# A change to a kernel

A Trainium2 kernel in raw Bass. Each change is traced through the code before it is run; then its result is given, and at the end why.

## The inputs

From the reference program:

~~~python
kernel_name = 'mk_seq_preln_d1_jaxref_r8_418462'
_drawn_inputs = setup_inputs
def setup_inputs(seed: int=0):
    np.random.seed(seed)
    _w = jnp.asarray
    def _L0_attn_setup():
        import jax, jax.numpy as jnp
        import numpy as np
        key = jax.random.key(seed)
        k1, k2, k3 = jax.random.split(key, 3)
        B, S, D, N = (2, 256, 128, 16)
        H = D // N
        x = jax.random.normal(k1, (B, S, D), dtype=jnp.float32)
        W_qkv = jax.random.normal(k2, (N, D, 3 * H), dtype=jnp.float32) / np.sqrt(D).astype(np.float32)
        W_out = jax.random.normal(k3, (N, H, D), dtype=jnp.float32) / np.sqrt(D).astype(np.float32)
        return {'x': x, 'W_qkv': W_qkv, 'W_out': W_out}
    _L0_attn_in = _L0_attn_setup()
    def _L0_ffn_setup():
        import jax, jax.numpy as jnp
        import numpy as np
        E, K = (8, 2)
        B, S, H, F = (2, 256, 128, 512)
        EPS = 1e-12
        def _expert_ffn(xf, Wi_e, bi_e, Wg_e, bg_e, Wo_e, bo_e, g_e, b_e):
            h = jax.nn.gelu(xf @ Wi_e + bi_e, approximate=False) * jax.nn.sigmoid(xf @ Wg_e + bg_e)
            r = xf + (h @ Wo_e + bo_e)
            mu = jnp.mean(r, axis=-1, keepdims=True)
            var = jnp.mean(jnp.square(r - mu), axis=-1, keepdims=True)
            return (r - mu) * jax.lax.rsqrt(var + EPS) * g_e + b_e
        key = jax.random.key(seed)
        ks = jax.random.split(key, 8)
        s = 0.02
        return {'x': jax.random.normal(ks[0], (B, S, H), jnp.float32), 'Wr': jax.random.normal(ks[1], (H, E), jnp.float32) * s, 'br': jnp.zeros((E,), jnp.float32), 'Wi': jax.random.normal(ks[2], (E, H, F), jnp.float32) * s, 'bi': jnp.zeros((E, F), jnp.float32), 'Wg': jax.random.normal(ks[3], (E, H, F), jnp.float32) * s, 'bg': jnp.zeros((E, F), jnp.float32), 'Wo': jax.random.normal(ks[4], (E, F, H), jnp.float32) * s, 'bo': jnp.zeros((E, H), jnp.float32), 'gamma': jnp.ones((E, H), jnp.float32), 'beta': jnp.zeros((E, H), jnp.float32)}
    _L0_ffn_in = _L0_ffn_setup()
    _d = {'L0_attn_x': _L0_attn_in['x'], 'L0_attn_W_qkv': _L0_attn_in['W_qkv'], 'L0_attn_W_out': _L0_attn_in['W_out'], 'L0_ffn_Wr': _L0_ffn_in['Wr'], 'L0_ffn_br': _L0_ffn_in['br'], 'L0_ffn_Wi': _L0_ffn_in['Wi'], 'L0_ffn_bi': _L0_ffn_in['bi'], 'L0_ffn_Wg': _L0_ffn_in['Wg'], 'L0_ffn_bg': _L0_ffn_in['bg'], 'L0_ffn_Wo': _L0_ffn_in['Wo'], 'L0_ffn_bo': _L0_ffn_in['bo'], 'L0_ffn_gamma': _L0_ffn_in['gamma'], 'L0_ffn_beta': _L0_ffn_in['beta']}
    _x0 = _d['L0_attn_x']
    _d['L0_attn_x'] = jax.random.normal(jax.random.fold_in(jax.random.key(seed), 1), (16, 512, 128), dtype=_x0.dtype)
    del _x0
    return _d
def setup_inputs(seed=0):
    import zlib
    import numpy as np
    out = dict(_drawn_inputs(seed))
    spreads = {'L0_ffn_br': (0.0, 0.1),
     'L0_ffn_bi': (0.0, 0.8),
     'L0_ffn_bg': (0.0, 0.8),
     'L0_ffn_bo': (0.0, 0.34),
     'L0_ffn_gamma': (1.0, 0.2),
     'L0_ffn_beta': (0.0, 0.1)}
    factors = {'L0_ffn_Wi': 5.908, 'L0_ffn_Wg': 8.0, 'L0_ffn_Wo': 5.387}
    for name, (base, spread) in spreads.items():
        noise = np.random.default_rng([zlib.crc32(name.encode()), seed]).standard_normal(out[name].shape)
        drawn = base * np.exp(spread * noise) if base else spread * noise
        out[name] = jnp.asarray(drawn.astype(out[name].dtype))
    for name, factor in factors.items():
        out[name] = (out[name] * factor).astype(out[name].dtype)
    return out
~~~

## The kernel

This version passes the check below. Parts that the changes do not touch are left out, as marked.

~~~python
import concourse.bass as bass
from concourse import mybir
from contextlib import ExitStack
def attention_and_routed_experts(nc, x, w_qkv, w_out, wr, br, wi, bi, wg, bg, wo, bo, gamma, beta, out,
                                 BATCHES=16):
    F32, F32R, BF16, I32 = mybir.dt.float32, mybir.dt.float32r, mybir.dt.bfloat16, mybir.dt.int32
    ALU, ACT, AX = mybir.AluOpType, mybir.ActivationFunctionType, mybir.AxisListType
    B, S, D = x.shape
    NH, _, HD3 = w_qkv.shape
    HD = HD3 // 3
    E, _, F = wi.shape
    P = 128
    NT = S // P
    G = 4
    NG = NH // G
# ... lines 16 to 21 left out
    with ctx:
        part = ctx
        def sb(name, shape, dt=F32):
            return part.enter_context(nc.sbuf_tensor(name, shape, dt))
# ... lines 26 to 29 left out
        x1_d = nc.dram_tensor("x1_scratch", (BATCHES * S, D), F32).ap()
        xn2_d = nc.dram_tensor("xn2_scratch", (BATCHES * S, D), F32).ap()
# ... lines 32 to 47 left out
        logits = sb("logits", [P, BATCHES * NT, E])
# ... lines 49 to 60 left out
        q_stack = sb("q_stack", [P, NG, S], F32R)
        k_stack = sb("k_stack", [P, NG, S], F32R)
# ... lines 63 to 89 left out
        x1_done = sem("x1_done")
# ... lines 91 to 95 left out
        q_stacked = [sem(f"q_stacked{g}") for g in range(NG)]
        k_stacked = [sem(f"k_stacked{g}") for g in range(NG)]
# ... lines 98 to 106 left out
        pv_read = sem("pv_read")
# ... lines 108 to 112 left out
        x1_stored = sem("x1_stored")
        xn2_stored = sem("xn2_stored")
# ... lines 115 to 119 left out
        def use(name, b):
            if isinstance(b, int) and b < 0:
                return HEAD.index(name) + 1
            order = MISC_LAST if isinstance(b, int) and b == BATCHES - 1 else MISC
# ... lines 124 to 139 left out
        def items(phase):
            a, bg_, pvg, _, order = phase
            for kind, k in order:
                if kind == "A" and a is None or kind in ("B", "mT") and bg_ is None \
                        or kind in ("PV", "OT") and pvg is None:
                    continue
                yield kind, k
        def passes(eng, body, n):
            if n > 1:
                with eng.Fori(0, n - 1) as b:
                    body(b, False)
            body(n - 1, True)
        def wait_apart(eng, sem_, value):
            if not isinstance(value, int):
                value = eng.to_reg(value)
                eng.wait_ge(consts, 1)
            eng.wait_ge(sem_, value)
        block = attention.enter_context(nc.Block())
        @block.sync
        def _(sp):
            qkv_v = w_qkv.rearrange("n d h -> d n h")
            for w, c in ((wq, 0), (wk, 1), (wv, 2)):
                sp.dma_start(w[:, :].rearrange("d (n h) -> d n h", h=HD),
                             qkv_v[:, :, c * HD:(c + 1) * HD]).then_inc(w_loaded, 16)
            sp.dma_start(wout[:, :], w_out.rearrange("n h d -> (n h) d")).then_inc(w_loaded, 16)
            sp.dma_start(wr_sb[:, :], wr).then_inc(w_loaded, 16)
            sp.dma_start(br_bc[:, :], br.rearrange("(a e) -> a e", a=1).broadcast_to([P, E])).then_inc(w_loaded, 16)
            def load_x(nb):
                if not (isinstance(nb, int) and nb == 0):
                    wait_apart(sp, ln1_done, nb)
                sp.dma_start(x_in[:, :, :], x[nb, :, :].rearrange("(i p) d -> p i d", p=P)).then_inc(x_loaded, 16)
            def stack(nb, first):
                for g in range(NG):
                    if g == 0:
                        wait_apart(sp, hi_done, 2 * nb + 2)
                        wait_apart(sp, lo_done, 2 * nb + 2)
                    if not first:
                        wait_apart(sp, st_written, (nb - 1) * (NG * NB_) + NB_ * (g + 1))
                        wait_apart(sp, kpad_done, (nb - 1) * NH + G * (g + 1))
                    sp.dma_start(q_stack[MROW:P, g, :].bitcast(F32), zeros[MROW:P, :]).then_inc(q_stacked[g], 16)
                    for c in range(TERMS):
                        rows = slice(32 * c, 32 * c + 32)
                        src = slice(32 * g, 32 * g + 32)
# ... lines 183 to 196 stand in the diff
            sp.wait_ge(consts, 1)
# ... lines 198 to 205 stand in the diff
            def c_(ins):
                nonlocal n
                n += 1
                ins.then_inc(const_a, 1)
                pool.wait_ge(const_a, n)
            c_(pool.memset(ident[:, :], 0.0))
            c_(pool.affine_select(out=ident[:, :], in_=ident[:, :], compare_op=ALU.not_equal, fill=1.0, base=0,
                                  pattern=[[-1, P]], channel_multiplier=1))
            c_(pool.tensor_copy(identb[:, :], ident[:, :]))
            c_(pool.memset(maskneg[:, :], 0.0))
            c_(pool.affine_select(out=maskneg[:, :], in_=maskneg[:, :], compare_op=ALU.is_ge, fill=MASK, base=0,
                                  pattern=[[-1, P]], channel_multiplier=1))
            c_(pool.memset(fold[:, :], 0.0))
            for half in (0, -P // 2):
                c_(pool.affine_select(out=fold[:, :], in_=fold[:, :], compare_op=ALU.not_equal, fill=1.0, base=half,
                                      pattern=[[-1, P // 2]], channel_multiplier=1))
            c_(pool.memset(ones_col[:, :], 1.0))
            c_(pool.memset(rowmask[:, :], 1.0))
            for c in range(TERMS):
                part = rowmask[32 * c:32 * c + 32, :]
                c_(pool.affine_select(out=part, in_=part, compare_op=ALU.is_ge, fill=0.0, base=0,
                                      pattern=[[-HD, G]], channel_multiplier=1))
# ... lines 228 to 241 left out
            def causal_zeros(b, g):
                for j in range(G):
                    wait_apart(pool, exp_done, b * (NG * NB_) + NB_ * g + 3 * (j + 1))
# ... lines 245 to 260 left out
            passes(pool, body, BATCHES)
        @block.tensor
        def _(pe):
# ... lines 264 to 282 left out
            def a_step(nb, g, s):
                i, pair = s // 2, s % 2
                n = nb * (NG * NA) + NA * g + s
# ... lines 286 to 289 left out
                if not (isinstance(nb, int) and nb == 0 and g == 0 and s < 2):
                    pe.wait_ge(sa_read, n - 1)
                width = max(2 * P, P * (i + 1))
                for h in range(2):
                    nc.tensor.matmul(sa[:, s % 2, h, 0:width], q_stack[:, g, i * P:(i + 1) * P],
                                     k_pad[:, G * g + 2 * pair + h, 0:width], start=True, stop=True)
                    last = nc.tensor.matmul(sa[:, s % 2, h, i * P:(i + 1) * P], identb[:, :], maskneg[:, :],
                                            start=False, stop=True, skip_group_check=True)
                last.then_inc(sa_written, 1)
            def b_step(b, g, t):
                j, part = t // 3, t % 3
                n = b * (NG * NB_) + NB_ * g + t
                if t == 0:
                    pe.wait_ge(act_sb, b * NG + g + 1)
                if g > 0 or t >= 2:
                    pe.wait_ge(exp_done, n - 1)
                h = G * g + j
                buf = st[:, t % 2, :]
                if part == 0:
                    mm = [(0, 0, 512)]
                elif part == 1:
                    mm = [(1, 0, 384)]
                else:
                    mm = [(3, 0, 256), (2, 256, 256)]
                for kk, at, w in mm:
                    last = nc.tensor.matmul(buf[:, at:at + w], k_pad[:, h, kk * P:(kk + 1) * P],
                                            q_stack[:, g, S - w:S], start=True, stop=True)
                last.then_inc(st_written, 1)
            def pv_part(b, g, kk):
# ... lines 319 to 326 stand in the diff
                                            probs[:, g % 2, j, PT_OFF[kk]:PT_OFF[kk] + w],
                                            start=(kk == 0), stop=True, skip_group_check=True)
                if kk == NT - 1:
                    last.then_inc(pv_written, 1)
            def body(b, last_pass):
                for phase in phases(last_pass):
                    a, bg_, pvg, with_prep, _ = phase
                    if with_prep:
                        prep(b)
                    for kind, k in items(phase):
                        if kind == "A":
                            a_step(b + 1 if a == 0 else b, a, k)
                        elif kind == "mT":
                            misc_free(f"mT{bg_}", b)
                            pe.wait_ge(sa_read, b * (NG * NA) + NA * (bg_ + 1))
                            for i in range(NT):
                                last = nc.tensor.transpose(misc[0:MROW + G, i * P:(i + 1) * P],
                                                           neg_max[:, bg_ % 2, i, :], ident[:, :])
                            last.then_inc(misc_written, 1)
                        elif kind == "B":
                            b_step(b, bg_, k)
                        elif kind == "PV":
                            pv_part(b, pvg, k)
                        elif kind == "V":
# ... lines 351 to 357 stand in the diff
                            last.then_inc(misc_written, 1)
                        elif kind == "RT":
                            misc_free("RT", b)
                            pe.wait_ge(om_done, (b + 1) * NG)
                            for h in range(HD):
                                last = nc.tensor.matmul(misc[:, h * (P // 2):(h + 1) * (P // 2)],
                                                        o_masked[:, h, :, :, :].rearrange("p n i c -> p (n i c)"),
                                                        fold[:, :], start=True, stop=True)
                            last.then_inc(misc_written, 1)
                        elif kind == "R2":
                            misc_free("R2", b)
                            for i in range(NT):
                                last = nc.tensor.transpose(misc[:, i * P:(i + 1) * P], attn_T[:, i * P:(i + 1) * P],
                                                           ident[:, :])
                            last.then_inc(misc_written, 1)
                        elif kind == "XT":
                            misc_free("XT", b)
                            pe.wait_ge(ln2_done, b + 1)
                            for i in range(NT):
                                last = nc.tensor.transpose(misc[:, i * P:(i + 1) * P], xn2[:, i, :], ident[:, :])
                            last.then_inc(misc_written, 1)
                        elif kind == "LG":
# ... lines 380 to 390 left out
            passes(pe, body, BATCHES)
        @block.scalar
        def _(act):
            act.wait_ge(consts, 1)
            def copy_misc(name, b, out_, in_, scale=1.0, extra=None):
                act.wait_ge(misc_written, use(name, b))
                ins = nc.scalar.activation(out_, in_, ACT.Copy, scale=scale)
                ins.then_inc(misc_read, 1)
                return ins
            def hi_part(name, b, out_, scale):
                act.wait_ge(misc_written, use(name, b))
                nc.scalar.activation(out_, misc[:, :], ACT.Copy, scale=scale).then_inc(hi_done, 1)
            def prep(b):
                copy_misc("xnT", b, xnT[:, :], misc[:, :])
                for c in range(NG):
                    if not (isinstance(b, int) and b < 0):
                        act.wait_ge(q_stacked[c], 16 * (TERMS + 1) * (b + 1))
                        act.wait_ge(k_stacked[c], 16 * TERMS * (b + 1))
                hi_part("Q", b, q_hi[:, :], SCALE)
                hi_part("K", b, k_hi[:, :], 1.0)
            def values(b):
                act.wait_ge(misc_written, use("V", b))
                if not (isinstance(b, int) and b < 0):
                    act.wait_ge(pv_written, (b + 1) * NG)
                nc.scalar.activation(v_aug[:, :, :, 0:HD],
                                     misc[:, :].rearrange("p (i n h) -> p i n h", i=NT, h=HD),
# ... lines 417 to 422 stand in the diff
                for phase in phases(last_pass):
                    a, bg_, pvg, with_prep, _ = phase
                    if with_prep:
                        prep(b)
                    for kind, k in items(phase):
                        if kind == "mT":
                            act.wait_ge(misc_written, use(f"mT{bg_}", b))
                            nc.scalar.activation(q_stack[MROW:MROW + G, bg_, :], misc[MROW:MROW + G, :],
                                                 ACT.Copy).then_inc(act_sb, 1)
                            act.wait_ge(act_sb, b * NG + bg_ + 1)
                            act.sem_inc(misc_read, 1)
                        elif kind == "B":
                            j, part = k // 3, k % 3
                            n = b * (NG * NB_) + NB_ * bg_ + k + 1
                            act.wait_ge(st_written, n)
                            if k == 0 and bg_ >= 2:
                                act.wait_ge(pv_written, b * NG + bg_ - 1)
                            lo, w, at = ((0, 512, 0), (512, 384, 0), (896, 384, 128))[part]
                            nc.scalar.activation(probs[:, bg_ % 2, j, lo:lo + w], st[:, k % 2, at:at + w],
                                                 ACT.Exp).then_inc(exp_done, 1)
                        elif kind == "PV" and k == NT - 1:
                            act.wait_ge(pv_written, b * NG + pvg + 1)
                            if pvg > 0:
                                act.wait_ge(misc_written, use(f"OT{pvg - 1}", b))
                            nc.scalar.activation(pv_sb[:, :], pv[:, :], ACT.Copy).then_inc(pv_read, 1)
# ... lines 448 to 456 left out
            passes(act, body, BATCHES)
        @block.vector
        def _(dve):
# ... lines 460 to 462 left out
            BEFORE, PER_PASS = 2, 2 + NG + 2
            done = [0]
            def link(ins, b, apart=False):
                done[0] += 1
                ins.then_inc(dve_chain, 1)
                if isinstance(b, int) and b < 0:
# ... lines 469 to 473 left out
            def layernorm(src, dst, st_, mv_, rs_, b, var_done, rstd_done, batch, ready):
# ... lines 475 to 482 left out
                for i in range(NT):
                    last = nc.vector.tensor_scalar(dst[:, i, :], src[:, i, :], mv_[:, i, 0:1], rs_[:, i:i + 1],
                                                   ALU.subtract, ALU.mult)
                last.then_inc(ready, 1)
            def prep(b):
                dve.wait_ge(x_loaded, 16 * (b + 2))
                layernorm(x_in, xn, stats, mv, rstd, b, var1_done, rstd1_done, b + 1, ln1_done)
                for c in range(NG):
                    if not (isinstance(b, int) and b < 0):
                        dve.wait_ge(q_stacked[c], 16 * (TERMS + 1) * (b + 1))
                        dve.wait_ge(k_stacked[c], 16 * TERMS * (b + 1))
                for name, hi, lo, scale, k in (("Q", q_hi, q_lo, SCALE, 1), ("K", k_hi, k_lo, 1.0, 2)):
                    dve.wait_ge(hi_done, 2 * (b + 1) + k)
                    nc.vector.scalar_tensor_tensor(lo[:, :], misc[:, :], scale, hi[:, :].bitcast(F32),
                                                   ALU.mult, ALU.subtract).then_inc(lo_done, 1)
                    dve.wait_ge(lo_done, 2 * (b + 1) + k)
                    dve.sem_inc(misc_read, 1)
            def pad_keys(nb, g, first):
                dve.wait_ge(k_stacked[g], 16 * TERMS * (nb + 1))
                if not first:
                    dve.wait_ge(st_written, (nb - 1) * (NG * NB_) + NB_ * (g + 1))
                for j in range(G):
                    nc.vector.tensor_scalar(k_pad[:, G * g + j, :], k_stack[:, g, :].bitcast(F32), rowmask[:, j:j + 1],
                                       None, ALU.mult).then_inc(kpad_done, 1)
            def reduce_step(nb, g, s):
                i, pair = s // 2, s % 2
                n = nb * (NG * NA) + NA * g + s + 1
# ... lines 510 to 519 left out
            def body(b, last_pass):
                done[0] = 0
                k_ = [0]
                for phase in phases(last_pass):
                    a, bg_, pvg, with_prep, _ = phase
# ... lines 525 to 530 left out
                    if pvg == 3 and not last_pass:
                        pad_keys(b + 1, 1, False)
                    for kind, k in items(phase):
                        if kind == "A":
                            nb = b + 1 if a == 0 else b
                            if k == 0:
                                if a >= 2:
                                    dve.wait_ge(misc_written, use(f"mT{a - 2}", b))
                                elif a == 0:
                                    dve.wait_ge(misc_written, use("mT2", b))
                            reduce_step(nb, a, k)
                        elif kind == "OT":
                            dve.wait_ge(misc_written, use(f"OT{pvg}", b))
                            ot = misc[:, :].rearrange("p (i j c) -> p i j c", i=NT, j=G)
                            link(nc.vector.reciprocal(rden[:, :, :], ot[:, :, :, HD]), b)
                            if pvg == 0 and (not isinstance(b, int) or b > 0):
                                dve.wait_ge(misc_written, use("RT", b - 1))
                            for c in range(2):
                                half = slice(c * (P // 2), (c + 1) * (P // 2))
                                dst = o_masked[half, :, G * pvg:G * pvg + G, :, c].rearrange("p h j i -> p i j h")
                                last = nc.vector.tensor_tensor(
                                    dst, ot[half, :, :, 0:HD],
                                    rden[half, :, :].unsqueeze(3).broadcast_to([P // 2, NT, G, HD]), ALU.mult)
                            last.then_inc(om_done, 1)
                            dve.wait_ge(om_done, b * NG + pvg + 1)
                            dve.sem_inc(misc_read, 1)
                        elif kind == "R2":
# ... lines 558 to 568 stand in the diff
                            dve.wait_ge(misc_written, use("LG", b))
                            nc.vector.tensor_tensor(logits[:, bass.ds(b * NT, NT), :],
                                                    misc[:, 0:NT * E].rearrange("p (i e) -> p i e", i=NT),
                                                    br_bc[:, :].unsqueeze(1).broadcast_to([P, NT, E]),
                                                    ALU.add).then_inc(logits_done, 1)
                            dve.wait_ge(logits_done, b + 1)
                            dve.sem_inc(misc_read, 1)
                assert last_pass or done[0] == PER_PASS, done
            passes(dve, body, BATCHES)
        attention.close()
        part = ctx
        TT = BATCHES * NT
        NTOK = TT * P
        UNROLL = 8
# ... lines 583 to 588 stand in the diff
        wo_sb = sb("wo_sb", [P, E * FC * D])
        stage = sb("stage", [P, 4, F])
        b_all = sb("b_all", [P, F])
        b_rest = sb("b_rest", [P, F])
        b_part = sb("b_part", [P, 3, F], BF16)
        b_stack = sb("b_stack", [P, F], BF16)
        b_sel = sb("b_sel", [P, 2 * E * P], BF16)
        bo_bc = sb("bo_bc", [P, E * D])
        gamma_bc = sb("gamma_bc", [P, E * D])
        beta_bc = sb("beta_bc", [P, E * D])
        upper = sb("upper", [P, P], BF16)
        onesb = sb("onesb", [P, P], BF16)
        iota_e = sb("iota_e", [P, E])
        iota_p = sb("iota_p", [P, P])
        iota_s = sb("iota_s", [P, TILES])
        iota_t = sb("iota_t", [P, TT])
        value = sb("value", [P, TT, 2])
        slot_id = sb("slot_id", [P, TILES])
# ... lines 607 to 614 stand in the diff
        iota_i = sb("iota_i", [P, max(2 * TT, TILES, P)], I32)
        shifted = sb("shifted", [P, TT, E])
        ex = sb("ex", [P, TT, E])
        pr = sb("pr", [P, TT, E])
        pr2 = sb("pr2", [P, TT, E])
        tmp = sb("tmp", [P, TT, E])
        oh = [sb(f"oh{c}", [P, TT, E]) for c in range(2)]
        chosen = sb("chosen", [P, TT, E], BF16)
        mx = sb("mx", [P, TT])
        sm = sb("sm", [P, TT])
        pm = sb("pm", [P, TT, 2])
        first = sb("first", [P, TT])
        tot = sb("tot", [P, E, TT])
        cum = sb("cum", [P, E, TT])
        cmp_ = sb("cmp_", [P, E, TT])
        one_t = sb("one_t", [P, E * TT])
        slot = sb("slot", [P, E, TT])
        count = sb("count", [P, E])
        start = sb("start", [P, E])
        ntile = sb("ntile", [P, E])
        tend = sb("tend", [P, E])
        base = sb("base", [P, E])
# ... lines 637 to 639 left out
        cmp_s = sb("cmp_s", [P, TILES, E])
        exp_f = sb("exp_f", [P, TILES])
        tab_f = sb("tab_f", [P, 3, TILES])
        tab_i = sb("tab_i", [P, TILES], I32)
        counts_ps = pb("counts_ps", [P, 2, TT * E])
        table_ps = pb("table_ps", [P, TILES])
# ... lines 646 to 658 left out
        onehot_done = sem("onehot_done")
        onehot_used = sem("onehot_used")
# ... lines 661 to 664 left out
        def _(sp):
            for k in range(2 * E):
                m, e = k // E, k % E
                if k >= 4:
                    sp.wait_ge(w_lo_done, k - 3)
                sp.dma_start(stage[:, k % 4, :], (wi, wg)[m][e, :, :]).then_inc(stage_loaded[k % 4], 16)
                if k == 3:
                    sp.wait_ge(bias_done, 1)
                    for c in range(3):
                        sp.dma_start(b_all[32 * c:32 * c + E, :], bi).then_inc(bias_loaded, 16)
                        sp.dma_start(b_all[32 * c + E:32 * c + 2 * E, :], bg).then_inc(bias_loaded, 16)
            for e in range(E):
                sp.dma_start(wo_sb[:, e * FC * D:(e + 1) * FC * D].rearrange("p (c d) -> p c d", c=FC),
                             wo[e, :, :].rearrange("(c p) d -> p c d", p=P)).then_inc(ffn_loaded, 16)
            for dst, src in ((bo_bc, bo), (gamma_bc, gamma), (beta_bc, beta)):
                sp.dma_start(dst[:, :], src.rearrange("e d -> (e d)").rearrange("(a n) -> a n", a=1)
                             .broadcast_to([P, E * D])).then_inc(ffn_loaded, 16)
            sp.wait_ge(ffn_loaded, 16 * (E + 3))
        @block.gpsimd
        def _(pool):
# ... lines 685 to 690 left out
            def iota(dst, width, step, base_, mult):
                c_(pool.iota(iota_i[:, 0:width], pattern=[[step, width]], base=base_, channel_multiplier=mult))
# ... lines 693 to 700 left out
            iota(iota_p[:, :], P, 1, 0, 0)
            iota(iota_s[:, :], TILES, 1, 0, 0)
            c_(pool.iota(iota_i[:, 0:2 * TT], pattern=[[2 * P, TT], [1, 2]], base=1, channel_multiplier=2))
            c_(pool.tensor_copy(value[:, :, :].rearrange("p t c -> p (t c)"), iota_i[:, 0:2 * TT]))
            iota(slot_id[:, :], TILES, P, 2 * NTOK + 1, 1)
            c_(pool.memset(b_sel[:, :], 0.0))
            for c in range(3):
                rows = b_sel[32 * c:32 * c + 32, :].rearrange("r (m q) -> r m q", q=P)
                c_(pool.affine_select(out=rows, in_=rows, compare_op=ALU.not_equal, fill=1.0, base=0,
                                      pattern=[[-1, 2 * E], [0, P]], channel_multiplier=1))
            c_(pool.memset(b_stack[:, :], 0.0))
            pool.memset(iota_i[:, 0:1], 0).then_inc(r_ready, 1)
        @block.scalar
        def _(act):
            act.wait_ge(shifted_done, 1)
            nc.scalar.activation(ex[:, :, :], shifted[:, :, :], ACT.Exp).then_inc(exp_ready, 1)
            for k in range(2 * E):
                m, e = k // E, k % E
                act.wait_ge(stage_loaded[k % 4], 16 * (k // 4 + 1))
                nc.scalar.activation(w_hi[m][:, e * F:(e + 1) * F], stage[:, k % 4, :],
                                     ACT.Copy).then_inc(w_hi_done, 1)
        @block.tensor
        def _(pe):
            pe.wait_ge(r_ready, 1)
            pe.wait_ge(chosen_done, 1)
            rhs = chosen[:, :, :].rearrange("p t e -> p (t e)")
            nc.tensor.matmul(counts_ps[:, 0, :], upper[:, :], rhs, start=True, stop=True)
            nc.tensor.matmul(counts_ps[:, 1, :], onesb[:, :], rhs, start=True, stop=True).then_inc(counts_done, 1)
# ... lines 729 to 737 stand in the diff
        def _(dve):
            V = nc.vector
            n = 0
            def link(ins):
                nonlocal n
                n += 1
                ins.then_inc(r_chain, 1)
                dve.wait_ge(r_chain, n)
            def low_part(k):
                m, e = k // E, k % E
                dve.wait_ge(w_hi_done, k + 1)
                V.tensor_tensor(w_lo[m][:, e * F:(e + 1) * F], stage[:, k % 4, :],
                                w_hi[m][:, e * F:(e + 1) * F].bitcast(F32), ALU.subtract).then_inc(w_lo_done, 1)
            def over_e(ap):
                return ap.unsqueeze(2).broadcast_to([P, TT, E])
            ie = iota_e[:, :].unsqueeze(1).broadcast_to([P, TT, E])
            V.memset(b_all[:, :], 0.0).then_inc(bias_done, 1)
            link(V.tensor_reduce(mx[:, :], logits[:, :, :], AX.X, ALU.max))
            V.tensor_tensor(shifted[:, :, :], logits[:, :, :], over_e(mx[:, :]), ALU.subtract).then_inc(shifted_done, 1)
            dve.wait_ge(r_ready, 1)
            dve.wait_ge(exp_ready, 1)
            link(V.tensor_reduce(sm[:, :], ex[:, :, :], AX.X, ALU.add))
            link(V.reciprocal(sm[:, :], sm[:, :]))
            link(V.tensor_tensor(pr[:, :, :], ex[:, :, :], over_e(sm[:, :]), ALU.mult))
            src = pr
            for c in range(2):
                link(V.tensor_reduce(pm[:, :, c], src[:, :, :], AX.X, ALU.max))
                link(V.tensor_tensor(tmp[:, :, :], src[:, :, :], over_e(pm[:, :, c]), ALU.is_lt))
                link(V.scalar_tensor_tensor(tmp[:, :, :], tmp[:, :, :], BIG, ie, ALU.mult, ALU.add))
                link(V.tensor_reduce(first[:, :], tmp[:, :, :], AX.X, ALU.min))
                link(V.tensor_tensor(oh[c][:, :, :], ie, over_e(first[:, :]), ALU.is_equal))
                if c == 0:
                    link(V.scalar_tensor_tensor(pr2[:, :, :], oh[0][:, :, :], -2.0, pr[:, :, :], ALU.mult, ALU.add))
# ... lines 771 to 774 left out
            V.tensor_tensor(weight[:, :, :], pm[:, :, :], sm[:, :].unsqueeze(2).broadcast_to([P, TT, 2]), ALU.mult)
# ... lines 776 to 780 left out
            link(V.tensor_tensor_scan(cum[:, :, :].rearrange(flat), one_t[:, :], tot[:, :, :].rearrange(flat), 0.0,
                                      ALU.mult, ALU.add))
# ... lines 783 to 785 left out
            link(V.tensor_tensor(cmp_[:, :, :], count[:, :].unsqueeze(2).broadcast_to([P, E, TT]),
                                 iota_t[:, :].unsqueeze(1).broadcast_to([P, E, TT]), ALU.is_gt))
            link(V.tensor_reduce(ntile[:, :], cmp_[:, :, :], AX.X, ALU.add))
            link(V.tensor_tensor_scan(tend[:, :], one_t[:, 0:E], ntile[:, :], 0.0, ALU.mult, ALU.add))
            link(V.tensor_tensor(base[:, :], tend[:, :], ntile[:, :], ALU.subtract))
            link(V.scalar_tensor_tensor(base[:, :], base[:, :], float(P), start[:, :], ALU.mult, ALU.subtract))
            link(V.tensor_tensor(slot[:, :, :], cum[:, :, :], tot[:, :, :], ALU.subtract))
            link(V.tensor_tensor(slot[:, :, :], slot[:, :, :], base[:, :].unsqueeze(2).broadcast_to([P, E, TT]),
                                 ALU.add))
            link(V.tensor_tensor(slot[:, :, :], slot[:, :, :], within, ALU.add))
            for c in range(2):
                link(V.tensor_tensor(tmp[:, :, :], oh[c][:, :, :], slot[:, :, :].rearrange("p e t -> p t e"), ALU.mult))
                link(V.tensor_reduce(slot2[:, :, c], tmp[:, :, :], AX.X, ALU.add))
            link(V.tensor_copy(slot_i[:, :, :], slot2[:, :, :]))
            link(V.tensor_single_scalar(part_i[:, :, :], slot_i[:, :, :], P - 1, ALU.bitwise_and))
            link(V.tensor_copy(row_f[:, :], part_i[:, :, :].rearrange("p t c -> p (t c)")))
            link(V.tensor_single_scalar(part_i[:, :, :], slot_i[:, :, :], P.bit_length() - 1, ALU.logical_shift_right))
            link(V.tensor_copy(tile_f[:, :], part_i[:, :, :].rearrange("p t c -> p (t c)")))
            link(V.tensor_tensor(cmp_s[:, :, :], iota_s[:, :].unsqueeze(2).broadcast_to([P, TILES, E]),
                                 tend[:, :].unsqueeze(1).broadcast_to([P, TILES, E]), ALU.is_ge))
            link(V.tensor_reduce(exp_f[:, :], cmp_s[:, :, :], AX.X, ALU.add))
            link(V.tensor_scalar(exp_f[:, :], exp_f[:, :], float(E - 1), None, ALU.min))
            link(V.tensor_copy(expert[:, :], exp_f[:, :]))
# ... lines 809 to 822 stand in the diff
            link(V.tensor_copy(b_part[:, 0, :], b_all[:, :]))
            link(V.tensor_tensor(b_rest[:, :], b_all[:, :], b_part[:, 0, :], ALU.subtract))
            link(V.tensor_copy(b_part[:, 1, :], b_rest[:, :]))
            link(V.tensor_tensor(b_all[:, :], b_rest[:, :], b_part[:, 1, :], ALU.subtract))
# ... lines 827 to 833 stand in the diff
            link(V.tensor_scalar(tab_f[:, 0, :], tab_f[:, 0, :], 1.0, None, ALU.subtract))
            link(V.tensor_tensor(tab_f[:, 1, :], tab_f[:, 0, :], tab_f[:, 1, :], ALU.add))
            link(V.tensor_copy(table[:, :, 1], tab_f[:, 1, :]))
            link(V.tensor_scalar(tab_f[:, 2, :], tab_f[:, 0, :], 0.0, None, ALU.max))
            link(V.tensor_copy(tab_i[:, :], tab_f[:, 2, :]))
            V.tensor_single_scalar(table[:, :, 0], tab_i[:, :], 1, ALU.logical_shift_right).then_inc(table_done, 1)
            dve.wait_ge(table_done, 1)
        route.close()
        part = ctx
        NX, NR = 8, 4
        idx = sb("idx", [P, NX, 2], I32)
        xg = sb("xg", [P, NX, D])
        xg_hi = sb("xg_hi", [P, 2, P], F32R)
        xg_lo = sb("xg_lo", [P, 2, P], F32R)
        gelu = sb("gelu", [P, 2, F])
        gate = sb("gate", [P, 2, F])
        hid = sb("hid", [P, 2, F])
        hidT = sb("hidT", [P, 2, F])
        xb = sb("xb", [P, 2, D])
        res = sb("res", [P, NR, D])
        st6 = sb("st6", [P, 2, 6])
        mean_var = sb("mean_var", [P, NR, 2])
        inv_dev = sb("inv_dev", [P, NR])
# ... lines 857 to 877 left out
        def rounds(s, u, n):
            return 16 * (s // n + 1) if isinstance(s, int) else (s - u % n) * (16 // n) + 16
        def stages(eng, stage_fns):
            most = max(lag for lag, _ in stage_fns)
            def step(s, u):
                for lag, fn in stage_fns:
                    if isinstance(s, int) and not 0 <= s - lag < TILES:
# ... lines 885 to 890 left out
            full = TILES // UNROLL - (1 if peel_last else 0)
            if full > 1:
                with eng.Fori(1, full) as k:
                    for u in range(UNROLL):
                        step(k * UNROLL + u, u)
            for s in range(max(full, 1) * UNROLL, TILES + most):
                step(s, s % UNROLL)
        @block.gpsimd
        def _(pool):
            def gather(s, u):
                if not (isinstance(s, int) and s < NX):
                    pool.wait_ge(res_done, s - (NX - 1))
                    pool.wait_ge(scattered[u % NR], rounds(s, u, NR) - 32)
                pool.tensor_copy(idx[:, u, :], table[:, bass.ds(s, 1), :].rearrange("p a c -> p (a c)"))\
                    .then_inc(idx_done, 1)
                wait_apart(pool, idx_done, s + 1)
                pool.indirect_dma_start(xg[:, u, :], None, xn2_d[0:NTOK, :],
                                        bass.IndirectOffsetOnAxis(idx[:, u, 0:1], 0)).then_inc(gathered[u], 16)
# ... lines 909 to 913 left out
            def scatter(s, u):
                wait_apart(pool, z_done, s + 1)
                pool.indirect_dma_start(y2_d, bass.IndirectOffsetOnAxis(idx[:, u, 1:2], 0), z[:, u % NR, :], None)\
                    .then_inc(scattered[u % NR], 16)
            stages(pool, [(3, deviation), (4, scatter), (-3, gather)])
            for r in range(NR):
                pool.wait_ge(scattered[r], 16 * (TILES // NR))
        @block.tensor
        def _(pe):
            def transpose_x(s, u):
                pe.wait_ge(gathered[u], rounds(s, u, NX))
                if not (isinstance(s, int) and s < 1):
                    pe.wait_ge(xlo_done, s)
                nc.tensor.transpose(xt_ps[:, :], xg[:, u, :], ident[:, :]).then_inc(xt_written, 1)
            def up(s, u):
                b2 = u % 2
                e = nc.tensor.value_load(expert[0:1, bass.ds(s, 1)], min_val=0, max_val=E - 1)
                pe.wait_ge(xlo_done, s + 1)
                pe.wait_ge(xhi_done, s + 1)
                if not (isinstance(s, int) and s < 2):
                    pe.wait_ge(gate_done, s - 1)
                for m, dst in ((0, up_i), (1, up_g)):
                    nc.tensor.matmul(dst[:, b2, :], b_sel[:, bass.ds(e * P + m * E * P, P)], b_stack[:, :],
                                     start=True, stop=False)
                    hi = w_hi[m][:, bass.ds(e * F, F)]
                    lo = w_lo[m][:, bass.ds(e * F, F)]
# ... lines 940 to 943 left out
            def down(s, u):
                e = nc.tensor.value_load(expert[0:1, bass.ds(s, 1)], min_val=0, max_val=E - 1)
                pe.wait_ge(hidT_done, s + 1)
                if not (isinstance(s, int) and s < 1):
                    pe.wait_ge(res_done, s)
                for c in range(FC):
                    last = nc.tensor.matmul(y_ps[:, :], hidT[:, u % 2, c * P:(c + 1) * P],
                                            wo_sb[:, bass.ds(e * (FC * D) + c * D, D)],
                                            start=(c == 0), stop=(c == FC - 1))
                last.then_inc(y_written, 1)
            def transpose_h(s, u):
                pe.wait_ge(hid_done, s + 1)
                if not (isinstance(s, int) and s < 1):
# ... lines 957 to 963 left out
        def _(act):
            def activations(s, u):
                act.wait_ge(up_written, s + 1)
                if not (isinstance(s, int) and s < 2):
# ... lines 968 to 971 left out
            def evacuate_h(s, u):
                act.wait_ge(ht_written, s + 1)
                if not (isinstance(s, int) and s < 2):
                    act.wait_ge(y_written, s - 1)
                nc.scalar.activation(hidT[:, u % 2, :], ht_ps[:, :], ACT.Copy, scale=0.5).then_inc(hidT_done, 1)
            def high_x(s, u):
                act.wait_ge(xt_written, s + 1)
                if not (isinstance(s, int) and s < 2):
# ... lines 980 to 983 left out
        def _(dve):
            V = nc.vector
            def product(s, u):
                dve.wait_ge(gelu_done, s + 1)
                dve.wait_ge(gate_done, s + 1)
                if not (isinstance(s, int) and s < 2):
                    dve.wait_ge(ht_written, s - 1)
                V.scalar_tensor_tensor(hid[:, u % 2, :], gate[:, u % 2, :], 1.0, gelu[:, u % 2, :], ALU.add,
                                       ALU.mult).then_inc(hid_done, 1)
            def low_x(s, u):
                dve.wait_ge(xhi_done, s + 1)
                if not (isinstance(s, int) and s < 2):
# ... lines 996 to 998 left out
            def add_bias(s, u):
                e = nc.vector.value_load(expert[0:1, bass.ds(s, 1)], min_val=0, max_val=E - 1)
                dve.wait_ge(gathered[u], rounds(s, u, NX))
                V.tensor_tensor(xb[:, u % 2, :], xg[:, u, :], bo_bc[:, bass.ds(e * D, D)], ALU.add)\
# ... lines 1003 to 1017 left out
            def normalise(s, u):
                r = u % NR
                dve.wait_ge(dev_done, s + 1)
                if not (isinstance(s, int) and s < NR):
                    dve.wait_ge(scattered[r], rounds(s, u, NR) - 16)
                V.tensor_scalar(z[:, r, :], res[:, r, :], mean_var[:, r, 0:1], inv_dev[:, r:r + 1], ALU.subtract,
                                ALU.mult).then_inc(z_chain, 1)
            def scale(s, u):
                e_of[0] = nc.vector.value_load(expert[0:1, bass.ds(s, 1)], min_val=0, max_val=E - 1)
                dve.wait_ge(z_chain, 2 * s + 1)
                V.tensor_tensor(z[:, u % NR, :], z[:, u % NR, :], gamma_bc[:, bass.ds(e_of[0] * D, D)],
                                ALU.mult).then_inc(z_chain, 1)
            def shift(s, u):
                dve.wait_ge(z_chain, 2 * s + 2)
                V.tensor_tensor(z[:, u % NR, :], z[:, u % NR, :], beta_bc[:, bass.ds(e_of[0] * D, D)],
# ... lines 1033 to 1040 left out
        def _(sp):
            x1_v = x1_d.rearrange("(g i p) d -> g p i d", p=P, i=NT)
            y2_v = y2_d[0:2 * NTOK, :].rearrange("(g i p c) d -> g p i (c d)", p=P, i=NT, c=2)
            def load(g, u):
                sp.dma_start(y1[:, u, :, :], x1_v[g, :, :, :]).then_inc(comb_loaded[u], 16)
                sp.dma_start(y2[:, u, :, :], y2_v[g, :, :, :]).then_inc(comb_loaded[u], 16)
            out_v = out.rearrange("b (i p) d -> b p i d", p=P)
            def store(g, u):
                sp.wait_ge(comb_done, g + 1)
                sp.dma_start(out_v[g, :, :, :], acc[:, u, :, :]).then_inc(out_stored[u], 16)
# ... lines 1051 to 1056 left out
            for u in range(2):
                sp.wait_ge(out_stored[u], 16 * (GROUPS // 2))
        @block2.vector
        def _(dve):
            V = nc.vector
            for g in range(GROUPS):
# ... lines 1063 to 1066 left out
                for i in range(NT):
                    t = g * NT + i
                    last = V.scalar_tensor_tensor(acc[:, u, i, :], y2[:, u, i, 0:D], weight[:, t, 0:1],
                                                  y1[:, u, i, :], ALU.mult, ALU.add)
                last.then_inc(c_chain, 1)
                dve.wait_ge(c_chain, g + 1)
                for i in range(NT):
                    t = g * NT + i
                    last = V.scalar_tensor_tensor(acc[:, u, i, :], y2[:, u, i, D:2 * D], weight[:, t, 1:2],
                                                  acc[:, u, i, :], ALU.mult, ALU.add)
# ... lines 1077 to 1095 left out
~~~

## The check

Each version is built for the chip and then run in the instruction-level simulator with its race detector on. The run must end, and the outputs must be finite and agree with the reference within bounds. A version can fail by a data race, a semaphore race, a deadlock, NaN or inf, wrong values, a read of memory that it has not written, or a refusal by the build. The simulator fills memory that was never written with NaN and refuses most reads of bytes that still belong to an earlier tile.

## Change 1, to the kernel above

~~~diff
--- before.py
+++ after.py
@@ -183,14 +183,14 @@
                         sp.dma_start(q_stack[rows, g, :].bitcast(F32), (q_hi, q_lo, q_hi)[c][src, :].bitcast(F32)).then_inc(q_stacked[g], 16)
                         sp.dma_start(k_stack[rows, g, :].bitcast(F32), (k_hi, k_hi, k_lo)[c][src, :].bitcast(F32)).then_inc(k_stacked[g], 16)
             def body(b, last):
-                wait_apart(sp, x1_done, b)
+                wait_apart(sp, x1_done, b + 1)
                 sp.dma_start(x_res[:, :, :], x[b, :, :].rearrange("(i p) d -> p i d", p=P)).then_inc(xres_loaded, 16)
                 if not last:
                     load_x(b + 1)
                     stack(b + 1, False)
                 rows = x1_d.rearrange("(b i p) d -> b p i d", p=P, i=NT)
                 rows2 = xn2_d.rearrange("(b i p) d -> b p i d", p=P, i=NT)
-                wait_apart(sp, x1_done, b + 1)
+                wait_apart(sp, x1_done, b + 2)
                 sp.dma_start(rows[b, :, :, :], x1[:, :, :]).then_inc(x1_stored, 16)
                 wait_apart(sp, ln2_done, b + 1)
                 sp.dma_start(rows2[b, :, :, :], xn2[:, :, :]).then_inc(xn2_stored, 16)
@@ -198,8 +198,8 @@
             load_x(0)
             stack(0, True)
             passes(sp, body, BATCHES)
-            sp.wait_ge(x1_stored, 16 * BATCHES)
-            sp.wait_ge(xn2_stored, 16 * BATCHES)
+            sp.wait_ge(x1_stored, 16 * BATCHES + 1)
+            sp.wait_ge(xn2_stored, 16 * BATCHES + 1)
         @block.gpsimd
         def _(pool):
             n = 0
@@ -319,8 +319,7 @@
                 if kk == 0:
                     pe.wait_ge(masked, b * (NG * NB_) + NB_ * (g + 1))
                     pe.wait_ge(vaug_done, b + 1)
-                    if not (isinstance(b, int) and b == 0 and g == 0):
-                        pe.wait_ge(pv_read, b * NG + g)
+                    pe.wait_ge(pv_read, b * NG + g + 1)
                 for j in range(G):
                     w = S - kk * P
                     last = nc.tensor.matmul(pv[32 * j:32 * j + 32, kk * P:S], v_aug[:, kk, G * g + j, :],
@@ -351,7 +350,7 @@
                             values(b)
                         elif kind == "OT":
                             misc_free(f"OT{pvg}", b)
-                            pe.wait_ge(pv_read, b * NG + pvg + 1)
+                            pe.wait_ge(pv_read, b * NG + pvg + 2)
                             for i in range(NT):
                                 last = nc.tensor.transpose(misc[:, i * P:(i + 1) * P], pv_sb[:, i * P:(i + 1) * P],
                                                            ident[:, :])
@@ -417,6 +416,10 @@
                                      ACT.Copy).then_inc(vaug_done, 1)
                 act.wait_ge(vaug_done, b + 2)
                 act.sem_inc(misc_read, 1)
+            act.sem_inc(pv_read, 1)
+            act.sem_inc(x1_done, 1)
+            act.sem_inc(x1_stored, 1)
+            act.sem_inc(xn2_stored, 1)
             prep(-1)
             values(-1)
             def body(b, last_pass):
@@ -558,11 +561,11 @@
                             dve.wait_ge(misc_written, use("R2", b))
                             dve.wait_ge(xres_loaded, 16 * (b + 1))
                             if not isinstance(b, int) or b > 0:
-                                dve.wait_ge(x1_stored, 16 * b)
-                                dve.wait_ge(xn2_stored, 16 * b)
+                                dve.wait_ge(x1_stored, 16 * b + 1)
+                                dve.wait_ge(xn2_stored, 16 * b + 1)
                             nc.vector.tensor_tensor(x1[:, :, :], misc[:, :].rearrange("p (i d) -> p i d", i=NT),
                                                     x_res[:, :, :], ALU.add).then_inc(x1_done, 1)
-                            dve.wait_ge(x1_done, b + 1)
+                            dve.wait_ge(x1_done, b + 2)
                             dve.sem_inc(misc_read, 1)
                             layernorm(x1, xn2, stats2, mv2, rstd2, b, var2_done, rstd2_done, b, ln2_done)
                         elif kind == "LG":
@@ -583,6 +586,7 @@
         TILES = -(-(2 * TT + E - 1) // UNROLL) * UNROLL
         FC = F // P
         BIG = 2.0 * E
+        OH = 4
         y2_d = nc.dram_tensor("y2_scratch", (2 * NTOK + TILES * P, D), F32).ap()
         w_hi = [sb(n, [P, E * F], F32R) for n in ("wi_hi", "wg_hi")]
         w_lo = [sb(n, [P, E * F], F32R) for n in ("wi_lo", "wg_lo")]
@@ -607,8 +611,8 @@
         weight = sb("weight", [P, TT, 2])
         row_f = sb("row_f", [P, TT * 2])
         tile_f = sb("tile_f", [P, TT * 2])
-        one_r = sb("one_r", [P, 2, P])
-        one_s = sb("one_s", [P, 2, TILES])
+        one_r = sb("one_r", [P, OH, P])
+        one_s = sb("one_s", [P, OH, TILES])
         table = sb("table", [P, TILES, 2], I32)
         expert = sb("expert", [P, TILES], I32)
         route = part = ExitStack()
@@ -729,9 +733,10 @@
             pe.wait_ge(table_zero, 1)
             nc.tensor.matmul(table_ps[:, :], one_r[:, 0, :], one_s[:, 0, :], start=True, stop=True)\
                 .then_inc(onehot_used, 1)
-            with pe.Fori(0, TT) as t:
-                for c in range(2):
-                    pe.wait_ge(onehot_done, 2 * t + (c + 1))
+            pe.sem_inc(onehot_used, OH)
+            with pe.Fori(0, 2 * TT // OH) as t:
+                for c in range(OH):
+                    pe.wait_ge(onehot_done, OH * t + (c + 1))
                     nc.tensor.matmul(table_ps[:, :], one_r[:, c, :], one_s[:, c, :], start=False, stop=True,
                                      skip_group_check=True).then_inc(onehot_used, 1)
         @block.vector
@@ -809,14 +814,13 @@
             link(V.memset(one_r[:, 0, :], 0.0))
             V.memset(one_s[:, 0, :], 0.0).then_inc(table_zero, 1)
             vals = value[:, :, :].rearrange("p t c -> p (t c)")
-            dve.wait_ge(onehot_used, 1)
-            with dve.Fori(0, TT) as t:
-                for c in range(2):
-                    dve.wait_ge(onehot_used, 2 * t + c)
-                    V.tensor_scalar(one_r[:, c, :], iota_p[:, :], row_f[:, bass.ds(2 * t + c, 1)], None,
+            with dve.Fori(0, 2 * TT // OH) as t:
+                for c in range(OH):
+                    dve.wait_ge(onehot_used, OH * t + c + 1)
+                    V.tensor_scalar(one_r[:, c, :], iota_p[:, :], row_f[:, bass.ds(OH * t + c, 1)], None,
                                     ALU.is_equal)
-                    V.tensor_scalar(one_s[:, c, :], iota_s[:, :], tile_f[:, bass.ds(2 * t + c, 1)],
-                                    vals[:, bass.ds(2 * t + c, 1)], ALU.is_equal, ALU.mult).then_inc(onehot_done, 1)
+                    V.tensor_scalar(one_s[:, c, :], iota_s[:, :], tile_f[:, bass.ds(OH * t + c, 1)],
+                                    vals[:, bass.ds(OH * t + c, 1)], ALU.is_equal, ALU.mult).then_inc(onehot_done, 1)
             for k in range(2 * E):
                 low_part(k)
             dve.wait_ge(bias_loaded, 16 * 6)
@@ -827,7 +831,7 @@
             link(V.tensor_copy(b_part[:, 2, :], b_all[:, :]))
             for c in range(3):
                 V.tensor_copy(b_stack[32 * c:32 * c + 2 * E, :], b_part[32 * c:32 * c + 2 * E, c, :])
-            dve.wait_ge(onehot_used, 2 * TT + 1)
+            dve.wait_ge(onehot_used, 2 * TT + OH + 1)
             link(V.tensor_copy(tab_f[:, 0, :], table_ps[:, :]))
             link(V.tensor_scalar(tab_f[:, 1, :], tab_f[:, 0, :], 0.5, None, ALU.is_lt))
             link(V.tensor_tensor(tab_f[:, 1, :], tab_f[:, 1, :], slot_id[:, :], ALU.mult))
~~~

### Trace

1. The diff, in order:
- sync `body`: the two `x1_done` waits move from b and b+1 to b+1 and b+2. Buffers: `x_res`, `x1`.
- sync tail: the waits on `x1_stored` and `xn2_stored` become 16*BATCHES+1.
- tensor `pv_part`: the guarded wait `pv_read >= b*NG+g` becomes an unguarded `+1`. PSUM `pv`.
- tensor "OT": the `pv_read` wait goes from `+1` to `+2`. Buffer `pv_sb`.
- scalar: four `sem_inc(..., 1)` on `pv_read`, `x1_done`, `x1_stored`, `xn2_stored`, before `prep(-1)`.
- vector "R2": waits on `x1_stored`, `xn2_stored` gain 1; the own wait on `x1_done` becomes b+2.
- `OH = 4`; `one_r` and `one_s` grow from two slots to OH.
- tensor table loop: `pe.sem_inc(onehot_used, OH)`, then `Fori(0, 2 * TT // OH)` with OH matmuls a trip.
- vector table loop: the separate wait for 1 goes; the in-loop wait is `OH * t + c + 1`; slots and columns use OH.
- vector tail: the final wait is `2 * TT + OH + 1`.

2. `x1_done`. Scalar adds 1 at its start, so the sync wait for b=0 (value 1) is met. Could the vector increment meet it instead? That increment stands after `dve.wait_ge(xres_loaded, 16 * (b + 1))`, and the `x_res` load is issued after the sync wait. So the vector's first increment is causally later, and takes the count to 2. The second sync wait for b=0 is 2, after the first `x1` write; for b=15 it is 17 = 1+16. In pass 1 the `x_res` load waits for 2, the first R2 add. The old meaning is kept.

3. `x1_stored` and `xn2_stored`. Each gets 1 from scalar and 16 per store. For b=1 the vector waits for 17 = 1+16. Can 17 be reached with part of a store missing? The second store waits for `x1_done >= 3`, and the vector add that gives it follows the wait for 17, so only one store can contribute. The `xn2` store waits on `ln2_done`, later in the same pass. Is the scalar seed ordered before the first store's increments? The first store needs `x1_done >= 2`, whose R2 input hangs on `om_done`, on "OT", and on the scalar's `pv_read` increments, all later on scalar's stream. Final value 257 = 16*16+1 matches the sync wait. The Trainium skill's DMA page does say a DMA semaphore must be 0 at first DMA use and be waited on in multiples of 16; here it holds 1. The arithmetic is right, and whether a tool enforces that rule is not stated, so this remains a risk rather than a shown failure.

4. `pv_read`. After the seed it is 1. `pv_part(0, 0, 0)` waits for 1. Group 1 waits for 2, meaning seed plus the copy of group 0. In general b*NG+g+1 means b*NG+g copies, the old count. "OT" for group 0 waits for 2: the copy of group 0. Last: b=15, g=3 gives 64 before PV and 65 before OT, with 64 copies plus the seed. Group 0's copy needs `pv_written`, so no rival increment exists for the first wait. That closes it.

5. Shapes. S=512, so NT=4, TT=64, and 2*TT=128; 128 // 4 = 32 trips with no remainder. Columns `OH * t + c` run 0 to 127, each once. TILES = ceil((128+7)/8)*8 = 136. Growth per partition: 2*128*4 = 1024 bytes and 2*136*4 = 1088 bytes. The total cannot be formed from the printed lines, and the growth is small. Slots 1 to 3 are fully written by the vector before a matmul reads them; slot 0 is memset for the initial matmul. Operand types are unchanged.

6. `onehot_done`. The vector increments once per k = 4t+c, after the `one_s` write; PE waits for k+1. For k=0 it is 1, for k=64 it is 65, for k=127 it is 128. Matching.

7. `onehot_used`. What does each value stand for? The initial matmul adds 1, `pe.sem_inc(onehot_used, OH)` adds 4, and matmul k adds 1. After matmul k completes, the count is 1+4+k+1 = k+6. The vector writing item k reuses slot k mod 4, last read by matmul k-4, whose completion gives k+2. The wait is `OH * t + c + 1` = k+1.

8. By hand. k=4 (t=1, c=0): the wait is 5. Initial matmul plus the increment of 4 is already 5, with no loop matmul done. The vector then rewrites `one_r[:, 0, :]` and `one_s[:, 0, :]`, which matmul 0 reads. Is there another order? Matmul 0 waits for `onehot_done >= 1`, which orders it after the first write but not before the second. The vector waits on nothing else inside the loop. k=64: the wait is 65, matmul 59 complete gives 65, while slot 0 is still owed to matmul 60, which gives 66. k=127: the wait is 128, matmul 123 gives 129. So every reuse is one short.

9. Does the older code share this? With two slots and no seed, matmul k-2 gives 1+(k-2)+1 = k, and the wait was `2 * t + c` = k. It was exact, so the shortfall is new.

10. First trip too. The vector's k=0 wait is 1, and slot 0 is being read by the initial matmul. The increment of 4 is a sequencer operation; the Trainium skill's PSUM page states that such an operation waits only for dispatch of earlier engine instructions, not completion. So the 4 can land while the initial matmul is in flight, meeting waits 1 to 4, and slot 0 is overwritten under the read. The removed `dve.wait_ge(onehot_used, 1)` was safe because only the matmul could then supply that 1. Here two increments can meet the wait, which also resembles a semaphore race, but its effect is an unordered write against a read.

11. Final wait: 128+4+1 = 133 equals the total, so `table_ps` is read after all matmuls. No deadlock: each wait is at or below what will arrive.

12. Weighing. The attention seeds keep their counts, with a rule-of-use risk on the two store semaphores. The one-hot ring is one short on every reuse, whatever the treatment of the sequencer increment; even with PE increments in order, k=4 writes slot 0 with nothing ordering it after matmul 0. Wrong table values could follow on some timings, but the detector should meet the unordered access first. A semaphore-race report at the k=0 wait is the nearest alternative. The forecast is a data race on `one_r` / `one_s`.

Verdict before the run: it fails with a data race (chance of passing: 4 in 100).

### Result

The version failed with a semaphore race.

~~~text
SemaphoreRace: DVE (I-7832) waits for semaphore $157 onehot_used >= 1, which can be met by PE (I-2721) (incremented it to 1) and also by PE (I-2722) (incremented it to 5): on hardware the wait may pass after either.
~~~

## Trying a fix

Step 10 found it: DVE's first in-loop wait for 1 (I-7832) is met by the initial matmul (I-2721) or the `OH` increment (I-2722, to 5). The two need an order, and the wait must count both; step 8's one-short slot reuse needs one more.

~~~diff
--- before.py
+++ after.py
@@ -734,4 +734,5 @@
             nc.tensor.matmul(table_ps[:, :], one_r[:, 0, :], one_s[:, 0, :], start=True, stop=True)\
                 .then_inc(onehot_used, 1)
+            pe.wait_ge(onehot_used, 1)
             pe.sem_inc(onehot_used, OH)
             with pe.Fori(0, 2 * TT // OH) as t:
@@ -817,5 +818,5 @@
             with dve.Fori(0, 2 * TT // OH) as t:
                 for c in range(OH):
-                    dve.wait_ge(onehot_used, OH * t + c + 1)
+                    dve.wait_ge(onehot_used, OH * t + c + 2)
                     V.tensor_scalar(one_r[:, c, :], iota_p[:, :], row_f[:, bass.ds(OH * t + c, 1)], None,
                                     ALU.is_equal)
~~~

The increment of 4 now follows the initial matmul's completion, so k=0 waits for 2 and counts both. Item k waits for k+2, exactly what matmul k-4 gives. The last wait is 129 of 133, and matmul k-4 needs only an earlier item, so no deadlock arises. Later matmul increments follow the counted ones in queue order, as with two slots. The main remaining risk is a later fault this one hid. Chance of passing: 88 in 100.

The patched version passed the check.

The pass confirms that the two hunks together clear the reported race; neither was run alone, so the `+ 2` rests on the count, and the patched version was not run on a chip. That "the wait must count both" was too strict: once the increment of 4 follows the initial matmul's, it is ordered after the one increment that a wait for 1 counts, so the order alone answers the reported race by the rule. The `+ 2` is needed for the slot reuse. The patch cures the fault and keeps four slots and the priming increment. It gives up only the overlap of `pe.sem_inc` with the initial matmul. "The last wait is 129 of 133" holds inside the loop; the tail's `2 * TT + OH + 1` waits for 133.

## Why change 1 failed

For a wait for at least a count, an increment it did not count, and whose amount could meet the wait in place of one it counted, is safe only if ordered after the wait or after the increments it counted. The priming increment was neither: the PSUM page lets a sequencer operation run once earlier engine work is dispatched. Before the change, every later increment needed `onehot_done`, which follows the wait.

A chip can be harmed: item 0's product may enter `table_ps` an extra time (not run).

The trace in hindsight. Step 10 had the reported fault: "Here two increments can meet the wait, which also resembles a semaphore race". It was then folded into a data race, and step 12 placed it second: "the detector should meet the unordered access first". That order was assumed, and the run contradicted it. The ambiguous wait belongs to k=0, while the ring shortfall first bites at k=4. The printed lines also show a matmul's increment and a sequencer's increment back to back on PE, with no wait between them, which is the form that the message reports as a semaphore race.

The shortfall in steps 7 and 8 recounts correctly: matmul k-4 gives k+2 against a wait of k+1. It is a second real fault in the failing version, but no run reported it; the patched version waits for k+2. Step 3's doubt about seeding `x1_stored` and `xn2_stored` did not stop the passing run. The DMA page still says such a semaphore must be 0 at first DMA use, and nothing shown settles the chip.

To carry over. When a change primes a semaphore with `sem_inc` behind an engine instruction that increments the same semaphore, check whether the two increments are ordered and whether a wait can be met by either; if they are unordered and one can, expect a semaphore race, even where the later counts also leave a data race. Recount what value each slot reuse needs, including the priming matmul's own increment.
